# Pairwise bilinear interactions of 40 embedded fields feeding a three-layer network

A Trainium2 kernel in raw Bass, and a series of changes to it. Each change is traced through the code, then its result is given.

The kernel forms 20 blocks of two embedded fields each: four from 1000-row tables by one-hot matmuls, sixteen from rows gathered by the Pool queue and transposed on the tensor engine. For each of 200 slots the tensor engine multiplies an item by pair weights into the three-deep ring `u`, and the vector engine multiplies that by the partner item into the twenty-deep ring `prod`. Selector matmuls then sum products into `zp` bank by bank, Pool folds some product halves together first, and the scalar engine copies items to `xt` and `xq` and sums to `z_sb`. A three-layer top network follows, with its first two layers' weights loaded over the small tables and ids in `late`. Every engine runs its own program, and counting semaphores order all of them.

## The inputs

The reference program's inputs, by name, type and shape:

~~~text
dense_ctx: float32 [512, 16]
ids: int32 [512, 40]
tbl_0: float32 [1000, 64]
tbl_1: float32 [12500, 64]
tbl_2: float32 [12500, 64]
tbl_3: float32 [1000, 64]
tbl_4: float32 [12500, 64]
tbl_5: float32 [12500, 64]
tbl_6: float32 [125000, 64]
tbl_7: float32 [12500, 64]
tbl_8: float32 [12500, 64]
tbl_9: float32 [12500, 64]
tbl_10: float32 [1000, 64]
tbl_11: float32 [12500, 64]
tbl_12: float32 [1250, 64]
tbl_13: float32 [1000, 64]
tbl_14: float32 [1250, 64]
tbl_15: float32 [1250, 64]
tbl_16: float32 [12500, 64]
tbl_17: float32 [12500, 64]
tbl_18: float32 [125000, 64]
tbl_19: float32 [1000, 64]
tbl_20: float32 [12500, 64]
tbl_21: float32 [1250, 64]
tbl_22: float32 [1000, 64]
tbl_23: float32 [1000, 64]
tbl_24: float32 [1250, 64]
tbl_25: float32 [12500, 64]
tbl_26: float32 [12500, 64]
tbl_27: float32 [12500, 64]
tbl_28: float32 [1000, 64]
tbl_29: float32 [1000, 64]
tbl_30: float32 [1250, 64]
tbl_31: float32 [1000, 64]
tbl_32: float32 [1250, 64]
tbl_33: float32 [1000, 64]
tbl_34: float32 [1000, 64]
tbl_35: float32 [1000, 64]
tbl_36: float32 [12500, 64]
tbl_37: float32 [1250, 64]
tbl_38: float32 [12500, 64]
tbl_39: float32 [1000, 64]
W_top1: float32 [796, 512]
b_top1: float32 [512]
W_top2: float32 [512, 256]
b_top2: float32 [256]
W_top3: float32 [256, 1]
L0_rec_W: float32 [780, 64, 64]
~~~

## The kernel

This version passes the check below.

~~~python
from contextlib import ExitStack
import numpy as np
import concourse.bass as bass
from concourse import mybir
F32 = mybir.dt.float32
I32 = mybir.dt.int32
ALU = mybir.AluOpType
ACT = mybir.ActivationFunctionType
P = 128
B = 512
BT = B // P
F = 40
D = 64
NB = F // 2
DENSE = 16
H1, H2 = 512, 256
M1, M2 = H1 // P, H2 // P
NQ = NB // 2
SMALL = 1000
TC = -(-SMALL // P)
SMALL_BLOCKS = [0, 1, 3, 5]
NSM = len(SMALL_BLOCKS)
GATHERED = [k for k in range(NB) if k not in SMALL_BLOCKS]
LO, HI = 0, 1
def slots_in_order():
    slots = []
    for k in range(NB):
        slots += [("unit", k, q, h) for q in range(k // 2) for h in (LO, HI)]
        if k % 2:
            slots += [("cell", k, k // 2, 0), ("diag", k, k // 2, 0)]
    return slots
SLOTS = slots_in_order()
NS = len(SLOTS)
AT = {s: n for n, s in enumerate(SLOTS)}
FIRST_SLOT = [0] + [next(n for n, s in enumerate(SLOTS) if s[1] == k) for k in range(1, NB)]
QUAD_END = [AT["diag", 2 * m + 1, m, 0] for m in range(NQ)]
W_AT = {n: at for at, n in enumerate(n for n, s in enumerate(SLOTS) if s[0] != "diag")}
PIECE = 8
NP = -(-len(W_AT) // PIECE)
PIECE_LAST = [max(n for n, at in W_AT.items() if at // PIECE == q) for q in range(NP)]
RW = 5
FOLDED = {6: 3, 7: 4, 8: 6, 9: 9}
FOLDS_AFTER = [0] * 22 + [2, 2, 2, 2, 2, 3, 1, 3, 7, 0]
def batches_in_order():
    out = []
    for m in range(NQ):
        units = [(k, q) for k in (2 * m, 2 * m + 1) for q in range(m)]
        n = FOLDED.get(m, 0)
        for j in range(m):
            out.append(("units", m, units[2 * j:2 * j + 2], (j + 1) * n // m > j * n // m))
        out.append(("quad", m, [], False))
    return out
BATCHES = batches_in_order()
NBATCH = len(BATCHES)
FOLDS = [u for what, m, us, folded in BATCHES if folded for u in us]
PR, UR = 20, 3
GR, XR = 4, 4
OHR = 7
def outputs(b):
    what, m, units, folded = BATCHES[b]
    out = []
    for k, q in units:
        for a in range(2):
            halves = [(AT["unit", k, q, h], a) for h in ((LO,) if folded else (LO, HI))]
            out.append((halves, [(2 * k + a, 4 * q + f) for f in range(4)]))
    if what == "quad":
        for a in range(2):
            out.append(([(AT["cell", 2 * m + 1, m, 0], a)], [(4 * m + a, 4 * m + 2 + f) for f in range(2)]))
        out.append(([(AT["diag", 2 * m + 1, m, 0], 0)], [(4 * m + 2, 4 * m + 3), (4 * m, 4 * m + 1)]))
    return out
def places():
    out, bank, used = [], 0, [0] * 4
    for b in range(NBATCH):
        widths = [len(pairs) for _, pairs in outputs(b)]
        if any(u + w > 32 for u, w in zip(used, widths)):
            bank, used = bank + 1, [0] * 4
        out.append((bank, used[:len(widths)]))
        for g, w in enumerate(widths):
            used[g] += w
    return out
PLACES = places()
NZ = PLACES[-1][0] + 1
BANK_END = [max(b for b in range(NBATCH) if PLACES[b][0] == t) for t in range(NZ)]
OPENS = {(t, g): min(b for b in range(NBATCH) if PLACES[b][0] == t and len(PLACES[b][1]) > g)
         for t in range(NZ) for g in range(4)}
CLOSES = {(t, g): max(b for b in range(NBATCH) if PLACES[b][0] == t and len(PLACES[b][1]) > g)
          for t in range(NZ) for g in range(4)}
def batch_last(b):
    what, m, units, _ = BATCHES[b]
    return AT[("unit",) + tuple(units[-1]) + (HI,)] if units else QUAD_END[m]
SLOT_BATCH = {}
for _b in range(NBATCH):
    what, m, units, _ = BATCHES[_b]
    for _u in units:
        SLOT_BATCH[AT[("unit",) + _u + (LO,)]] = SLOT_BATCH[AT[("unit",) + _u + (HI,)]] = _b
    if what == "quad":
        SLOT_BATCH[QUAD_END[m] - 1] = SLOT_BATCH[QUAD_END[m]] = _b
def groups():
    out = []
    for b in range(NBATCH):
        if b and len(out[-1]) == 1 and PLACES[b][0] == PLACES[b - 1][0]:
            out[-1].append(b)
        else:
            out.append([b])
    return out
GROUPS = groups()
LAG = 3
FOLD_LAG = 10
def sum_slots():
    at = [max(batch_last(b) + (FOLD_LAG if BATCHES[b][3] else LAG) for b in g) for g in GROUPS]
    return [min(max(at[:n + 1]), NS) for n in range(len(GROUPS))]
SUM_SLOT = sum_slots()
def sum_slot(group):
    return SUM_SLOT[GROUPS.index(group)]
BANK_END_SLOT = [next(sum_slot(g) for g in GROUPS if b in g) for b in BANK_END]
DENSE_ROW = (NZ - 1) * P + P - DENSE
PRODS = [0]
for _s in SLOTS:
    PRODS.append(PRODS[-1] + (2 if _s[0] == "diag" else 1))
def item_slot(k):
    if k < 2:
        return 0
    return max(FIRST_SLOT[k] - (1 if k < 4 else 2), FIRST_SLOT[k - 1])
def look_up_slot(k):
    return 0 if k < 4 else item_slot(k) - 2
W1_AT = 12
WARM = 5
def program(nc, ids, ids_small, small, row_of, w_cell, w_diag, tables, w1, w2, w3, b1, b2, dense, ident, sel, sel4, out):
    with ExitStack() as ctx:
        def sb(name, shape, dt=F32):
            return ctx.enter_context(nc.sbuf_tensor(name, shape, dt))
        def psum(name, shape):
            return ctx.enter_context(nc.psum_tensor(name, shape, F32))
        def sem(name):
            return ctx.enter_context(nc.semaphore(name))
        ids_sb = sb("ids_sb", [P, BT, F], I32)
        gath = sb("gath", [P, GR, BT, 2, D])
        xt = sb("xt", [P, XR, B])
        xq = sb("xq", [P, NQ, 2, B])
        row_sb = sb("row_sb", [P, TC])
        w_ring = sb("w_ring", [P, RW, PIECE * P])
        wd_sb = sb("wd_sb", [P, NB // 2, D])
        prod = sb("prod", [P, PR, 2, B])
        ident_sb = sb("ident_sb", [P, P])
        sel_sb = sb("sel_sb", [P, 62])
        sel4_sb = sb("sel4_sb", [P, 60])
        w3_sb = sb("w3_sb", [P, M2])
        b1_sb = sb("b1_sb", [P, M1])
        b2_sb = sb("b2_sb", [P, M2])
        late = sb("late", [P, 2 * NZ * B + M1 * H2])
        one_hot = xq[:, NQ - OHR:NQ, :, :]
        z_sb = late[:, 0:NZ * B].rearrange("p (t n) -> p t n", n=B)
        w1_sb = late[:, NZ * B:2 * NZ * B].rearrange("p (t n) -> p t n", n=H1)
        w2_sb = late[:, 2 * NZ * B:].rearrange("p (t n) -> p t n", n=H2)
        small_sb = late[:, 0:2 * NSM * TC * D].rearrange("p (f c d) -> p f c d", c=TC, d=D)
        ids_bc = late[:, 2 * NSM * TC * D:2 * NSM * (TC * D + B)].bitcast(I32).rearrange("p (f n) -> p f n", n=B)
        h1_sb = prod[:, 0:2, :, :].rearrange("p a c n -> p (a c) n")
        h2_sb = prod[:, 2, :, :]
        y_sb = prod[0:1, 3, 0, :]
        zeros = prod[:, PR - 1, :, :]
        u = psum("u", [P, UR, 2, B])
        xp = psum("xp", [P, B])
        zp = psum("zp", [P, B])
        h1_ps = [u[:, (NS - 3 + m // 2) % UR, m % 2, :] for m in range(M1)]
        h2_ps, y_ps = u[:, (NS - 1) % UR, :, :], xp[0:1, :]
        warm_ready = sem("warm_ready")
        ids_in = sem("ids_in")
        row_in = sem("row_in")
        small_in = [sem(f"small_in{s}") for s in range(NSM)]
        small_first_in = sem("small_first_in")
        ids_bc_in = [sem(f"ids_bc_in{s}") for s in range(NSM)]
        ident_in = sem("ident_in")
        sel_in = sem("sel_in")
        diag_in = sem("diag_in")
        w_in = [sem(f"w_in{r}") for r in range(RW)]
        tower_in = sem("tower_in")
        gathered = [sem(f"gathered{r}") for r in range(GR)]
        hot_ready = sem("hot_ready")
        hot_used = sem("hot_used")
        item_done = sem("item_done")
        x_ready = sem("x_ready")
        xq_ready = sem("xq_ready")
        u_filled = sem("u_filled")
        prod_ready = sem("prod_ready")
        folded = sem("folded")
        summed = sem("summed")
        z_ready = sem("z_ready")
        h1_mm = sem("h1_mm")
        h1_act = sem("h1_act")
        h1_dve = sem("h1_dve")
        h2_mm = sem("h2_mm")
        h2_act = sem("h2_act")
        h2_dve = sem("h2_dve")
        y_mm = sem("y_mm")
        y_ready = sem("y_ready")
        stored = sem("stored")
        block = ctx.enter_context(nc.Block())
        @block.sync
        def _(sp):
            def load_small(s):
                sp.dma_start(ids_bc[:, 2 * s:2 * s + 2, :],
                             ids_small[:, 2 * s:2 * s + 2, :]).then_inc(ids_bc_in[s], 16)
                sp.dma_start(small_sb[:, 2 * s:2 * s + 2, :, :],
                             small[:, 2 * s:2 * s + 2, :, :]).then_inc(small_in[s], 16)
            def load_w(q):
                if q >= RW:
                    sp.wait_ge(u_filled, PIECE_LAST[q - RW] + 1)
                sp.dma_start(w_ring[:, q % RW, :], w_cell[q]).then_inc(w_in[q % RW], 16)
            sp.dma_start(ids_sb[:, :, :], ids).then_inc(ids_in, 16)
            sp.dma_start(ids_bc[:, 0:2, :], ids_small[:, 0:2, :]).then_inc(ids_bc_in[0], 16)
            sp.dma_start(small_sb[:, 0:2, 0:TC // 2, :], small[:, 0:2, 0:TC // 2, :]).then_inc(small_first_in, 16)
            sp.dma_start(small_sb[:, 0:2, TC // 2:TC, :], small[:, 0:2, TC // 2:TC, :]).then_inc(small_in[0], 16)
            sp.dma_start(ident_sb[:, :], ident).then_inc(ident_in, 16)
            load_small(1)
            load_w(0)
            sp.dma_start(sel_sb[:, :], sel).then_inc(sel_in, 16)
            sp.dma_start(sel4_sb[:, :], sel4).then_inc(sel_in, 16)
            sp.dma_start(wd_sb[:, :, :], w_diag).then_inc(diag_in, 16)
            sp.wait_ge(gathered[0], 16 * 2 * BT)
            load_small(2)
            for q in range(1, NP):
                g, half = 1 + (q - 1) // 2, (q - 1) % 2
                if g < len(GATHERED):
                    sp.wait_ge(gathered[g % GR], 16 * BT * (2 * (g // GR) + 1 + half))
                load_w(q)
                if q == 2:
                    load_small(3)
                if q == W1_AT:
                    sp.wait_ge(item_done, SMALL_BLOCKS[-1] + 1)
                    sp.dma_start(w1_sb, w1).then_inc(tower_in, 16)
                    sp.dma_start(w2_sb, w2).then_inc(tower_in, 16)
                    sp.dma_start(w3_sb[:, :], w3).then_inc(tower_in, 16)
                    sp.dma_start(b1_sb[:, :], b1).then_inc(tower_in, 16)
                    sp.dma_start(b2_sb[:, :], b2).then_inc(tower_in, 16)
                    sp.dma_start(z_sb[P - DENSE:P, NZ - 1, :], dense).then_inc(tower_in, 16)
            sp.wait_ge(y_ready, 1)
            sp.dma_start(out, y_sb).then_inc(stored, 16)
            sp.wait_ge(stored, 16)
        @block.gpsimd
        def _(pool):
            def gather(g, half):
                k = GATHERED[g]
                f = 2 * k + half
                if half == 0 and g:
                    pool.wait_ge(gathered[(g - 1) % GR], 16 * 2 * BT * ((g - 1) // GR + 1))
                if half == 0 and g >= GR:
                    pool.wait_ge(item_done, GATHERED[g - GR] + 1)
                if half and g:
                    pool.wait_ge(gathered[g % GR], 16 * BT * (2 * (g // GR) + 1))
                for t in range(BT):
                    pool.indirect_dma_start(
                        gath[:, g % GR, t, half, :], None, tables[f],
                        bass.IndirectOffsetOnAxis(ap=ids_sb[:, t, f:f + 1], axis=0),
                    ).then_inc(gathered[g % GR], 16)
            def fold(k, q):
                lo, hi = AT["unit", k, q, LO], AT["unit", k, q, HI]
                pool.wait_ge(prod_ready, PRODS[hi + 1])
                pool.tensor_tensor(prod[:, lo % PR, :, :], prod[:, lo % PR, :, :], prod[:, hi % PR, :, :],
                                   ALU.add).then_inc(folded, 1)
            pool.wait_ge(ids_in, 16)
            done = 0
            for g in range(len(GATHERED)):
                for half in range(2):
                    gather(g, half)
                    for k, q in FOLDS[done:done + FOLDS_AFTER[2 * g + half]]:
                        fold(k, q)
                    done += FOLDS_AFTER[2 * g + half]
            for k, q in FOLDS[done:]:
                fold(k, q)
        @block.scalar
        def _(act):
            act.dma_start(row_sb[:, :], row_of).then_inc(row_in, 16)
            def take_sums(t):
                act.wait_ge(summed, BANK_END[t] + 1)
                act.activation(z_sb[:, t, :], zp[:, :], ACT.Copy).then_inc(z_ready, 1)
            for k in range(NB):
                for t in range(NZ - 1):
                    if k and item_slot(k - 1) <= BANK_END_SLOT[t] < item_slot(k):
                        take_sums(t)
                act.wait_ge(item_done, k + 1)
                if k >= XR:
                    act.wait_ge(prod_ready, PRODS[QUAD_END[(k - XR) // 2] + 1])
                act.activation(xt[:, k % XR, :], xp[:, :], ACT.Copy).then_inc(x_ready, 1)
                act.wait_ge(x_ready, k + 1)
                for h in range(2):
                    for half in range(2):
                        to, of = 64 * (k % 2) + 32 * half, 64 * half + 32 * h
                        act.activation(xq[to:to + 32, k // 2, h, :], xt[of:of + 32, k % XR, :],
                                       ACT.Copy).then_inc(xq_ready, 1)
            for t in range(NZ - 1):
                if BANK_END_SLOT[t] >= item_slot(NB - 1):
                    take_sums(t)
            act.wait_ge(summed, NBATCH)
            act.activation(z_sb[0:P - DENSE, NZ - 1, :], zp[0:P - DENSE, :], ACT.Copy).then_inc(z_ready, 1)
            act.wait_ge(tower_in, 16 * 6)
            for m in range(0, M1, 2):
                act.wait_ge(h1_mm, m + 1)
                act.activation(h1_sb[:, m, :], h1_ps[m], ACT.Relu,
                               bias=b1_sb[:, m:m + 1]).then_inc(h1_act, 1)
            act.wait_ge(h2_mm, 1)
            act.activation(h2_sb[:, 0, :], h2_ps[:, 0, :], ACT.Relu,
                           bias=b2_sb[:, 0:1]).then_inc(h2_act, 1)
            act.wait_ge(y_mm, 1)
            act.activation(y_sb, y_ps, ACT.Copy).then_inc(y_ready, 1)
        @block.tensor
        def _(pe):
            def form_item(k):
                if k:
                    pe.wait_ge(x_ready, k)
                if k in GATHERED:
                    g = GATHERED.index(k)
                    pe.wait_ge(ident_in, 16)
                    pe.wait_ge(gathered[g % GR], 16 * 2 * BT * (g // GR + 1))
                    for t in range(BT):
                        rows = gath[:, g % GR, t, :, :].rearrange("p a d -> p (a d)")
                        mm = pe.transpose(xp[:, t * P:(t + 1) * P], rows, ident_sb[:, :])
                    mm.then_inc(item_done, 1)
                    return
                s = SMALL_BLOCKS.index(k)
                if s == 0:
                    pe.wait_ge(small_first_in, 16)
                else:
                    pe.wait_ge(small_in[s], 16)
                for c in range(TC):
                    if s == 0 and c == TC // 2:
                        pe.wait_ge(small_in[0], 16)
                    pe.wait_ge(hot_ready, TC * s + c + 1)
                    for half in range(2):
                        mm = pe.matmul(xp[half * D:half * D + D, :], small_sb[:, 2 * s + half, c, :],
                                       one_hot[:, (TC * s + c) % OHR, half, :], start=c == 0, stop=c == TC - 1)
                    if c < TC - 1:
                        mm.then_inc(hot_used, 1)
                mm.then_inc(item_done, 1)
            def fill(n):
                what, k, m, h = SLOTS[n]
                if n >= UR:
                    pe.wait_ge(prod_ready, PRODS[n - UR + 1])
                if what == "diag":
                    pe.wait_ge(diag_in, 16)
                    pe.wait_ge(x_ready, k + 1)
                    pe.matmul(u[D:P, n % UR, 0, :], wd_sb[0:D, m, :], xt[0:D, (k - 1) % XR, :], start=True, stop=True)
                    pe.matmul(u[0:D, n % UR, 1, :], wd_sb[D:P, m, :], xt[D:P, k % XR, :],
                              start=True, stop=True).then_inc(u_filled, 1)
                    return
                q, at = divmod(W_AT[n], PIECE)
                if at == 0:
                    pe.wait_ge(w_in[q % RW], 16 * (q // RW + 1))
                moving = k if what == "unit" else k - 1
                if n in FIRST_SLOT:
                    pe.wait_ge(x_ready, moving + 1)
                for a in range(2):
                    rows = slice(a * D, a * D + D)
                    mm = pe.matmul(u[:, n % UR, a, :], w_ring[rows, q % RW, at * P:(at + 1) * P],
                                   xt[rows, moving % XR, :], start=True, stop=True)
                mm.then_inc(u_filled, 1)
            def sum_batch(b):
                what, m, units, is_folded = BATCHES[b]
                bank, rows = PLACES[b]
                if bank > 0 and b == BANK_END[bank - 1] + 1:
                    pe.wait_ge(z_ready, bank)
                if b == 0:
                    pe.wait_ge(sel_in, 32)
                pe.wait_ge(prod_ready, PRODS[batch_last(b) + 1])
                if is_folded:
                    pe.wait_ge(folded, FOLDS.index(units[-1]) + 1)
                outs = outputs(b)
                rounds = len(outs[0][0])
                for r in range(rounds):
                    for g, (halves, pairs) in enumerate(outs):
                        n, a = halves[r]
                        s = rows[g]
                        column = sel4_sb[:, 28 - s:60 - s] if len(pairs) == 4 else sel_sb[:, 30 - s:62 - s]
                        mm = pe.matmul(zp[32 * g:32 * g + 32, :], column, prod[:, n % PR, a, :],
                                       start=r == 0 and b == OPENS[bank, g],
                                       stop=r == rounds - 1 and b == CLOSES[bank, g])
                mm.then_inc(summed, 1)
            def top_tile(t):
                pe.wait_ge(z_ready, t + 1)
                for m in range(M1):
                    if t == 0:
                        pe.wait_ge(prod_ready, PRODS[NS - 2 + m // 2])
                    mm = pe.matmul(h1_ps[m], w1_sb[:, t, m * P:(m + 1) * P], z_sb[:, t, :],
                                   start=t == 0, stop=t == NZ - 1)
                    if t == NZ - 1:
                        mm.then_inc(h1_mm, 1)
            pe.wait_ge(warm_ready, 1)
            for _ in range(WARM):
                pe.matmul(u[:, 0, 0, :], zeros[:, 0, 0:P], zeros[:, 1, :], start=True, stop=True)
            for n in range(NS):
                for k in range(NB):
                    if item_slot(k) == n:
                        form_item(k)
                fill(n)
                for group in GROUPS:
                    if sum_slot(group) == n:
                        for b in group:
                            sum_batch(b)
            pe.wait_ge(tower_in, 16 * 6)
            for t in range(NZ - 2):
                top_tile(t)
            for group in GROUPS:
                if sum_slot(group) == NS:
                    for b in group:
                        sum_batch(b)
            for t in range(NZ - 2, NZ):
                top_tile(t)
            for t in range(M1):
                if t % 2 == 0:
                    pe.wait_ge(h1_act, t // 2 + 1)
                else:
                    pe.wait_ge(h1_dve, t // 2 + 1)
                for m in range(M2):
                    mm = pe.matmul(h2_ps[:, m, :], w2_sb[:, t, m * P:(m + 1) * P], h1_sb[:, t, :],
                                   start=t == 0, stop=t == M1 - 1)
                    if t == M1 - 1:
                        mm.then_inc(h2_mm, 1)
            pe.wait_ge(h2_act, 1)
            pe.matmul(y_ps, w3_sb[:, 0:1], h2_sb[:, 0, :], start=True, stop=False)
            pe.wait_ge(h2_dve, 1)
            pe.matmul(y_ps, w3_sb[:, 1:2], h2_sb[:, 1, :], start=False, stop=True).then_inc(y_mm, 1)
        @block.vector
        def _(dve):
            def look_up(s):
                for c in range(TC):
                    h = TC * s + c
                    if h >= OHR:
                        s0, c0 = divmod(h - OHR, TC)
                        if c0 == TC - 1:
                            dve.wait_ge(item_done, SMALL_BLOCKS[s0] + 1)
                        else:
                            dve.wait_ge(hot_used, (TC - 1) * s0 + c0 + 1)
                    if c == 0:
                        dve.wait_ge(ids_bc_in[s], 16)
                    dve.tensor_scalar(one_hot[:, h % OHR, :, :], ids_bc[:, 2 * s:2 * s + 2, :], row_sb[:, c:c + 1],
                                      None, ALU.is_equal).then_inc(hot_ready, 1)
            def multiply(n):
                what, k, m, h = SLOTS[n]
                dve.wait_ge(u_filled, n + 1)
                if n >= PR:
                    dve.wait_ge(summed, SLOT_BATCH[n - PR] + 1)
                if what == "diag":
                    dve.tensor_tensor(prod[D:P, n % PR, 0, :], u[D:P, n % UR, 0, :], xt[D:P, (k - 1) % XR, :],
                                      ALU.mult).then_inc(prod_ready, 1)
                    dve.tensor_tensor(prod[0:D, n % PR, 0, :], u[0:D, n % UR, 1, :], xt[0:D, k % XR, :],
                                      ALU.mult).then_inc(prod_ready, 1)
                    return
                if what == "unit":
                    if k == 2 * m + 2:
                        dve.wait_ge(xq_ready, 8 * (m + 1))
                    x = xq[:, m, h, :]
                else:
                    dve.wait_ge(x_ready, k + 1)
                    x = xt[:, k % XR, :]
                x = x.unsqueeze(1).broadcast_to([P, 2, B])
                dve.tensor_tensor(prod[:, n % PR, :, :], u[:, n % UR, :, :], x, ALU.mult).then_inc(prod_ready, 1)
            dve.memset(zeros, 0.0).then_inc(warm_ready, 1)
            dve.wait_ge(row_in, 16)
            for n in range(NS):
                for s, k in enumerate(SMALL_BLOCKS):
                    if look_up_slot(k) == n:
                        look_up(s)
                multiply(n)
            dve.wait_ge(tower_in, 16 * 6)
            for m in range(1, M1, 2):
                dve.wait_ge(h1_mm, m + 1)
                dve.tensor_scalar(h1_sb[:, m, :], h1_ps[m], b1_sb[:, m:m + 1], 0.0,
                                  ALU.add, ALU.max).then_inc(h1_dve, 1)
            dve.wait_ge(h2_mm, 2)
            dve.tensor_scalar(h2_sb[:, 1, :], h2_ps[:, 1, :], b2_sb[:, 1:2], 0.0,
                              ALU.add, ALU.max).then_inc(h2_dve, 1)
def pair_number(order, i, j):
    a, b = sorted((order[i], order[j]))
    return a * F - a * (a + 1) // 2 + b - a - 1, order[i] > order[j]
def pair_weight(w, order, i, j):
    n, swapped = pair_number(order, i, j)
    return w[n].T if swapped else w[n]
def cell_weights(w, order):
    got = np.zeros((NP, P, PIECE, P), w.dtype)
    for n, at in W_AT.items():
        what, k, m, h = SLOTS[n]
        for a in range(2):
            to = got[at // PIECE, a * D:a * D + D, at % PIECE]
            if what == "unit":
                for f in range(4):
                    to[:, 32 * f:32 * f + 32] = pair_weight(w, order, 2 * k + a, 4 * m + f)[:, 32 * h:32 * h + 32]
            else:
                for half in range(2):
                    to[:, half * D:half * D + D] = pair_weight(w, order, 4 * m + a, 4 * m + 2 + half)
    return got.reshape(NP, P, PIECE * P)
def diag_weights(w, order):
    got = np.zeros((P, NB // 2, D), w.dtype)
    for m in range(NB // 2):
        got[:D, m] = pair_weight(w, order, 4 * m, 4 * m + 1)
        got[D:, m] = pair_weight(w, order, 4 * m + 3, 4 * m + 2)
    return got
def top_rows(w, order):
    got = np.zeros((NZ * P, w.shape[1]), w.dtype)
    for b in range(NBATCH):
        bank, rows = PLACES[b]
        for g, (_, pairs) in enumerate(outputs(b)):
            for c, pair in enumerate(pairs):
                got[bank * P + 32 * g + rows[g] + c] = w[pair_number(order, *pair)[0]]
    got[DENSE_ROW:DENSE_ROW + DENSE] = w[F * (F - 1) // 2:]
    return tiles(got)
def tiles(w):
    return np.ascontiguousarray(w.reshape(-1, P, w.shape[1]).transpose(1, 0, 2))
def kernel(**inputs):
    import concourse.bacc as bacc
    from concourse.bass_utils import run_bass_kernel_spmd
    x = {name: np.asarray(a) for name, a in inputs.items()}
    sel = np.zeros((P, 62), np.float32)
    sel[:D, 30] = 1
    sel[D:, 31] = 1
    sel4 = np.zeros((P, 60), np.float32)
    for f in range(4):
        sel4[32 * f:32 * f + 32, 28 + f] = 1
    small_fields = [2 * k + half for k in SMALL_BLOCKS for half in range(2)]
    sizes = [x[f"tbl_{f}"].shape[0] for f in range(F)]
    first = [f for f in range(F) if sizes[f] == SMALL][:2 * NSM]
    rest = iter([f for f in range(F) if f not in first])
    order = [first[small_fields.index(f)] if f in small_fields else next(rest) for f in range(F)]
    ids = x["ids"][:, order]
    small = np.zeros((2 * NSM, TC * P, D), np.float32)
    for n, f in enumerate(first):
        small[n, :SMALL] = x[f"tbl_{f}"]
    data = {
        "ids": np.ascontiguousarray(ids.reshape(BT, P, F).transpose(1, 0, 2)),
        "ids_small": np.ascontiguousarray(ids[:, small_fields].T),
        "small": np.ascontiguousarray(small.reshape(2 * NSM, TC, P, D).transpose(2, 0, 1, 3)),
        "row_of": np.arange(TC * P, dtype=np.float32).reshape(TC, P).T.copy(),
        "w_cell": cell_weights(x["L0_rec_W"], order),
        "w_diag": diag_weights(x["L0_rec_W"], order),
        "w_top1": top_rows(x["W_top1"], order),
        "w_top2": tiles(x["W_top2"]),
        "w_top3": np.ascontiguousarray(x["W_top3"].reshape(M2, P).T),
        "b_top1": np.ascontiguousarray(x["b_top1"].reshape(M1, P).T),
        "b_top2": np.ascontiguousarray(x["b_top2"].reshape(M2, P).T),
        "dense": np.ascontiguousarray(x["dense_ctx"].T),
        "ident": np.eye(P, dtype=np.float32),
        "sel": sel,
        "sel4": sel4,
    }
    for f in order:
        if f not in first:
            data[f"tbl_{f}"] = x[f"tbl_{f}"]
    nc = bacc.Bacc("TRN2", target_bir_lowering=False, num_devices=1)
    arrays, aps = {}, {}
    for name, a in data.items():
        arrays[f"in_{name}"] = a
        aps[name] = nc.dram_tensor(f"in_{name}", a.shape, mybir.dt.from_np(a.dtype), kind="ExternalInput").ap()
    out = nc.dram_tensor("y", (B, 1), F32, kind="ExternalOutput").ap()
    ids_small = aps["ids_small"].unsqueeze(0).broadcast_to([P, 2 * NSM, B])
    program(nc, aps["ids"], ids_small, aps["small"], aps["row_of"],
            [aps["w_cell"][q] for q in range(NP)], aps["w_diag"], [aps.get(f"tbl_{f}") for f in order],
            aps["w_top1"], aps["w_top2"], aps["w_top3"], aps["b_top1"], aps["b_top2"], aps["dense"],
            aps["ident"], aps["sel"], aps["sel4"], out.rearrange("b o -> o b"))
    return run_bass_kernel_spmd(nc, [arrays], core_ids=[0]).results[0]["y"]
~~~

## The check

Each version is built for the chip and then run in the instruction-level simulator with its race detector on. The run must end, and the outputs must be finite and agree with the reference within bounds. A version can fail by a data race (a PSUM bank conflict among them), a semaphore race, a deadlock, NaN or inf, wrong values, a read of memory that it has not written, or a refusal by the build. The simulator fills memory that was never written with NaN and refuses most reads of bytes that still belong to an earlier tile.

## Change 1, to the kernel above

~~~diff
--- before.py
+++ after.py
@@ -3,6 +3,7 @@
 import concourse.bass as bass
 from concourse import mybir
 F32 = mybir.dt.float32
+BF16 = mybir.dt.bfloat16
 I32 = mybir.dt.int32
 ALU = mybir.AluOpType
 ACT = mybir.ActivationFunctionType
@@ -55,6 +56,8 @@
 FOLDS = [u for what, m, us, folded in BATCHES if folded for u in us]
 PR, UR = 20, 3
 GR, XR = 4, 4
+PARTS = 3
+CUT_AT = {0: 1, 1: 2, 5: 3}
 OHR = 7
 def outputs(b):
     what, m, units, folded = BATCHES[b]
@@ -149,6 +152,10 @@
         b2_sb = sb("b2_sb", [P, M2])
         late = sb("late", [P, 2 * NZ * B + M1 * H2])
         one_hot = xq[:, NQ - OHR:NQ, :, :]
+        one_hot16 = one_hot.bitcast(BF16)
+        parts = [None] + [prod[:, PR - 2 - 2 * s:PR - 2 * s, :, :].rearrange("p a c n -> p (a c n)").bitcast(BF16)
+                          [:, 0:PARTS * 2 * TC * D].rearrange("p (t f c d) -> p t f c d", t=PARTS, f=2, c=TC)
+                          for s in range(1, NSM)]
         z_sb = late[:, 0:NZ * B].rearrange("p (t n) -> p t n", n=B)
         w1_sb = late[:, NZ * B:2 * NZ * B].rearrange("p (t n) -> p t n", n=H1)
         w2_sb = late[:, 2 * NZ * B:].rearrange("p (t n) -> p t n", n=H2)
@@ -175,6 +182,10 @@
         w_in = [sem(f"w_in{r}") for r in range(RW)]
         tower_in = sem("tower_in")
         gathered = [sem(f"gathered{r}") for r in range(GR)]
+        hi_ready = sem("hi_ready")
+        mid_ready = sem("mid_ready")
+        lo_ready = sem("lo_ready")
+        rest_ready = sem("rest_ready")
         hot_ready = sem("hot_ready")
         hot_used = sem("hot_used")
         item_done = sem("item_done")
@@ -273,7 +284,15 @@
             def take_sums(t):
                 act.wait_ge(summed, BANK_END[t] + 1)
                 act.activation(z_sb[:, t, :], zp[:, :], ACT.Copy).then_inc(z_ready, 1)
+            def cut(s):
+                of = small_sb[:, 2 * s:2 * s + 2, :, :]
+                act.wait_ge(small_in[s], 16)
+                act.activation(parts[s][:, 0, :, :, :], of, ACT.Copy).then_inc(hi_ready, 1)
+                act.wait_ge(rest_ready, s)
+                act.activation(parts[s][:, 1, :, :, :], of, ACT.Copy).then_inc(mid_ready, 1)
             for k in range(NB):
+                if k in CUT_AT:
+                    cut(CUT_AT[k])
                 for t in range(NZ - 1):
                     if k and item_slot(k - 1) <= BANK_END_SLOT[t] < item_slot(k):
                         take_sums(t)
@@ -320,14 +339,18 @@
                 if s == 0:
                     pe.wait_ge(small_first_in, 16)
                 else:
-                    pe.wait_ge(small_in[s], 16)
+                    pe.wait_ge(lo_ready, s)
                 for c in range(TC):
                     if s == 0 and c == TC // 2:
                         pe.wait_ge(small_in[0], 16)
                     pe.wait_ge(hot_ready, TC * s + c + 1)
-                    for half in range(2):
-                        mm = pe.matmul(xp[half * D:half * D + D, :], small_sb[:, 2 * s + half, c, :],
-                                       one_hot[:, (TC * s + c) % OHR, half, :], start=c == 0, stop=c == TC - 1)
+                    h = (TC * s + c) % OHR
+                    for part in range(PARTS if s else 1):
+                        for half in range(2):
+                            table = parts[s][:, part, half, c, :] if s else small_sb[:, half, c, :]
+                            rows = one_hot16[:, h, half, 0:B] if s else one_hot[:, h, half, :]
+                            mm = pe.matmul(xp[half * D:half * D + D, :], table, rows, start=c == 0 and part == 0,
+                                           stop=c == TC - 1 and (part == PARTS - 1 or not s))
                     if c < TC - 1:
                         mm.then_inc(hot_used, 1)
                 mm.then_inc(item_done, 1)
@@ -421,7 +444,15 @@
         @block.vector
         def _(dve):
             def look_up(s):
+                of = small_sb[:, 2 * s:2 * s + 2, :, :]
+                if s:
+                    dve.wait_ge(hi_ready, s)
+                    dve.tensor_tensor(of, of, parts[s][:, 0, :, :, :], ALU.subtract).then_inc(rest_ready, 1)
                 for c in range(TC):
+                    if s and c == 2:
+                        dve.wait_ge(mid_ready, s)
+                        dve.tensor_tensor(parts[s][:, 2, :, :, :], of, parts[s][:, 1, :, :, :],
+                                          ALU.subtract).then_inc(lo_ready, 1)
                     h = TC * s + c
                     if h >= OHR:
                         s0, c0 = divmod(h - OHR, TC)
@@ -431,7 +462,8 @@
                             dve.wait_ge(hot_used, (TC - 1) * s0 + c0 + 1)
                     if c == 0:
                         dve.wait_ge(ids_bc_in[s], 16)
-                    dve.tensor_scalar(one_hot[:, h % OHR, :, :], ids_bc[:, 2 * s:2 * s + 2, :], row_sb[:, c:c + 1],
+                    to = one_hot16[:, h % OHR, :, 0:B] if s else one_hot[:, h % OHR, :, :]
+                    dve.tensor_scalar(to, ids_bc[:, 2 * s:2 * s + 2, :], row_sb[:, c:c + 1],
                                       None, ALU.is_equal).then_inc(hot_ready, 1)
             def multiply(n):
                 what, k, m, h = SLOTS[n]
~~~

The change splits the small tables after the first into three bfloat16 parts, kept in prod slots, and multiplies them by bfloat16 one-hot rows. Two things are to be checked: whether form_item has finished reading parts[s] before multiply writes the same prod slots, and whether cut and look_up can each reach the hi_ready, rest_ready and mid_ready increments that the other waits for.

`parts[1]`, `parts[2]` and `parts[3]` lie in `prod` slots 16-17, 14-15 and 12-13; each uses 3072 of the 4096 bfloat16 places there. `multiply(12)` is the first product in any of them and waits for `u_filled` 13. The tensor engine issues `form_item(5)` at slot 10, before `fill(12)`, and by the Trainium skill's page "TensorE: Matmul & The Clock Gate" matmuls complete in program order. Blocks 1 and 3 are formed at slots 0 and 3, far before products 16 and 14.

`cut(1)` waits for `look_up(1)`, which follows `look_up(0)`; apart from loads, that needs only `form_item(0)`, which awaits no `x_ready`. `look_up(1)` ends on `hot_used` 8 from `form_item(1)`, whose `x_ready` 1 the scalar engine raises before `cut(2)`. `look_up(3)`, at slot 8, needs products 0 to 7 and so `x_ready` 4, raised before `cut(3)`; iteration 4 before it needs only `prod_ready` 3 and `form_item(4)` at slot 6.

So each `hi_ready`, `rest_ready` and `mid_ready` is reached, and `pe.wait_ge(lo_ready, s)` holds the reads until the third part is written.

Verdict: it passes the check.

Result: the version passed the check.

## Change 2, on top of change 1

~~~diff
--- before.py
+++ after.py
@@ -291,8 +291,8 @@
                 act.wait_ge(rest_ready, s)
                 act.activation(parts[s][:, 1, :, :, :], of, ACT.Copy).then_inc(mid_ready, 1)
             for k in range(NB):
-                if k in CUT_AT:
-                    cut(CUT_AT[k])
+                if k < NSM - 1:
+                    cut(k + 1)
                 for t in range(NZ - 1):
                     if k and item_slot(k - 1) <= BANK_END_SLOT[t] < item_slot(k):
                         take_sums(t)
~~~

The change replaces the CUT_AT schedule, so the scalar engine calls cut(k + 1) at the start of iterations k = 0, 1 and 2. Two things are to be checked: whether the prod slots under parts[3] are free from cut(3) until form_item(5) has read them, and whether rest_ready can reach 3 with no x_ready increment that follows cut(3) on the scalar engine.

`parts[3]` lies in `prod` slots 12 and 13. The first product written there is `multiply(12)`, which waits for `u_filled` 13, and `fill(12)` stands behind `form_item(5)` at slot 10 on the tensor engine. `zeros` is slot 19. An earlier `cut(3)` meets no product in its slots, and this place holds.

`rest_ready` 3 is raised at the start of `look_up(3)`, which the vector engine runs at slot 8, behind `look_up(2)`. The last step of `look_up(2)` has `h` = 23; `divmod(16, 8)` is (2, 0), so it waits for `hot_used` 15. Blocks 0 and 1 give 14, and the fifteenth is the first chunk of `form_item(3)` at slot 3.

Before slot 3 the tensor engine meets `fill(2)`, where `pe.wait_ge(x_ready, moving + 1)` wants 3. The scalar engine raises that in iteration `k` = 2, after `cut(3)`. There `act.wait_ge(rest_ready, s)` wants 3. Scalar waits for vector, vector for tensor and tensor for scalar, and none of the three can move: a deadlock.

Verdict: it deadlocks.

Result: the version deadlocked.

~~~text
DeadlockException: Deadlock detected!
simulate(): machine quiescent with 25 timeline(s) still parked — deadlock:
  core 0 I-2331: parked on SemWait { wait: SyncWait { sync_type: semaphore, id: 130, ant_name: Some("hot_used"), wait_mode: sem_ge_imm, wait_value: Some(15), wait_reg: None }, receive_overhead_ns: 7 }
  core 0 I-2333: parked on DeviceAcquire { device: Engine { engine: DVE, component: WAIT_STAGE }, role: OTHER, parts: DeviceParts { mask: 65535, mode: 0 } }
  core 0 I-278: parked on SemWait { wait: SyncWait { sync_type: semaphore, id: 131, ant_name: Some("item_done"), wait_mode: sem_ge_imm, wait_value: Some(5), wait_reg: None }, receive_overhead_ns: 8 }
[cut]
~~~

## Change 3, to the kernel above

~~~diff
--- before.py
+++ after.py
@@ -55,7 +55,7 @@
 FOLDS = [u for what, m, us, folded in BATCHES if folded for u in us]
 PR, UR = 20, 3
 GR, XR = 4, 4
-OHR = 7
+OHR = 8
 def outputs(b):
     what, m, units, folded = BATCHES[b]
     out = []
~~~

The change raises OHR from 7 to 8, so one_hot has eight slots and covers xq[:, 2] through xq[:, 9]. Two things are to be checked: whether look_up's hot_used and item_done waits cover the last read of each slot in a ring of eight, and whether no one_hot slot is written or read after the scalar engine begins storing items in the same part of xq.

With `OHR` 8, `divmod(h - OHR, TC)` gives exactly (`s` - 1, `c`), and slot `h % OHR` equals `c`. Step `c` of `look_up(s)` therefore waits for `hot_used` 7 * (`s` - 1) + `c` + 1, or at `c` = 7 for `item_done` of the previous small block. That is the matmul pair that last read the slot, so the ring's own reuse is covered.

Slot 0 is now `xq[:, 2]`, and `act.activation(xq[to:to + 32, k // 2, h, :]` stores items 4 and 5 there. Item 4 goes to partitions 0 to 63 once `form_item(4)`, at slot 6, has raised `item_done` to 5. The vector engine enters `look_up(3)` at slot 8, and `h` = 24 writes all 128 partitions of `xq[:, 2]`.

Its waits by then include `xq_ready` 8 for items 0 and 1, `x_ready` 4, `u_filled` 8, `hot_used` 15 and `ids_bc_in[3]`. None reaches item 4's stores. Either order does damage: item 4 is overwritten before block 6 multiplies by it, or the rows for `form_item(5)` are. The two writes to `xq` race.

Verdict: it fails with a data race.

Result: the version failed with a data race.

~~~text
RaceCondition: Single-core race (core 0)
WRITE(xq) without proper synchronization with prior op WRITE(xq) which is Activation instruction #23, but this WRITE is only synchronized with Activation instructions through #17.
Prior Instruction I-695 : ACT Activation wait:S[x_ready]>=5 out=[dt.float32@xq_set+2048:[[10240, 32], [1, 512]]] in=[dt.float32@xt_set:[[2048, 32], [1, 512]], 0, 1, 0] func=ActivationFunctionType.Copy  update:S[xq_ready]++1
[cut]
~~~

## Change 4, to the kernel above

~~~diff
--- before.py
+++ after.py
@@ -105,13 +105,9 @@
     return out
 GROUPS = groups()
 LAG = 3
-FOLD_LAG = 10
-def sum_slots():
-    at = [max(batch_last(b) + (FOLD_LAG if BATCHES[b][3] else LAG) for b in g) for g in GROUPS]
-    return [min(max(at[:n + 1]), NS) for n in range(len(GROUPS))]
-SUM_SLOT = sum_slots()
+FOLD_LAG = 8
 def sum_slot(group):
-    return SUM_SLOT[GROUPS.index(group)]
+    return min(max(batch_last(b) + (FOLD_LAG if BATCHES[b][3] else LAG) for b in group), NS)
 BANK_END_SLOT = [next(sum_slot(g) for g in GROUPS if b in g) for b in BANK_END]
 DENSE_ROW = (NZ - 1) * P + P - DENSE
 PRODS = [0]
~~~

The change lowers FOLD_LAG from 10 to 8 and computes each group's sum_slot on its own, without the running maximum over earlier groups. Two things are to be checked: whether sum_batch calls run in batch order, as summed, z_ready and the OPENS and CLOSES flags require, and whether the Pool engine reaches each awaited fold without needing an item_done that PE raises after that wait.

Unit batch `j` of quad `m` ends at slot 2m² + 4j + 3 and the quad batch at 2m² + 4m + 1. With lags 3 and 8 the 28 groups get slots 8, 14, 20, 28, 34, 42, 50, 56, 64, 72, 78, 87, 95, 103, 113, 121, 129, 133, 143, 151, 159, 167, 173, 181, 189, 197, 200, 200. The sequence never falls, and the two at 200 run in list order, so batches run in order. `OPENS`, `CLOSES` and the `summed` counts hold, and `BANK_END_SLOT` places `take_sums` from the same function.

`FOLDS_AFTER` puts folds 0, 4, 8, 13 and 17 first behind gathers 11 to 15, which await blocks 11 to 15. Those are formed at slots 58, 70, 82, 96 and 110. The folds are awaited from slots 87, 103, 121, 133 and 151, each later than its block.

A fold also awaits its own products. `multiply(n)` needs the batch of slot `n - PR` summed; each batch is summed within 15 slots of its first slot, so by slot n - 5, before `fill(n)`. No wait points forward.

Verdict: it passes the check.

Result: the version passed the check.
